# Router products with both halves of the similarity matrix in one matmul, a joining add on VectorE, and a reordering of TensorE work in a slot

A Trainium2 kernel in raw Bass, reviewed for correctness before it was run.

## The reference

~~~python
import numpy as np
import jax
import jax.numpy as jnp
def _softmax(x, axis=-1):
    return jax.nn.softmax(x, axis=axis)
def _gelu(x):
    return jax.nn.gelu(x, approximate=True)
def _silu(x):
    return jax.nn.silu(x)
def _sigmoid(x):
    return jax.nn.sigmoid(x)
def _layernorm(x, axis=-1, eps=1e-05):
    m = jnp.mean(x, axis=axis, keepdims=True)
    v = jnp.var(x, axis=axis, keepdims=True)
    return (x - m) / jnp.sqrt(v + eps)
def _scatter_add(tgt, idx, src, axis=0):
    return tgt.at[idx].add(src)
def _segment_sum(src, seg, n):
    return jax.ops.segment_sum(src, seg, n)
kernel_name = 'mk_adaln_ffn_d1_seqx_r2_9ae607'
def setup_inputs(seed: int=0):
    np.random.seed(seed)
    _w = jnp.asarray
    def _rec_inputs():
        import jax
        import jax.numpy as jnp
        _rk = jax.random.key(seed)
        x = -0.0003929 + 0.9999 * jax.random.normal(jax.random.fold_in(_rk, 1), (64, 128, 512), jnp.float32)
        _lenS = 128 - jax.random.randint(jax.random.fold_in(_rk, 7), (64,), 0, max(1, 128 // 4) + 1, jnp.int32)
        _lenS2 = 128 - jax.random.randint(jax.random.fold_in(_rk, 8), (64,), 0, max(1, 128 // 4) + 1, jnp.int32)
        itok_B_0_2 = jax.random.randint(jax.random.fold_in(_rk, 11), (64,), 0, 3, jnp.int32)
        return (x, itok_B_0_2)
    x, itok_B_0_2 = _rec_inputs()
    def _L0_cond_setup():
        import jax, jax.numpy as jnp
        import numpy as np
        NEG_INF = -1e+30
        key = jax.random.key(seed)
        k1, k2, k3, k4, k5 = jax.random.split(key, 5)
        B, S, D, A = (16, 512, 512, 128)
        hidden = jax.random.normal(k1, (B, S, D), dtype=jnp.float32)
        W1 = jax.random.normal(k2, (D, A), dtype=jnp.float32) / np.sqrt(D)
        b1 = jax.random.normal(k3, (A,), dtype=jnp.float32) * 0.01
        v = jax.random.normal(k4, (A,), dtype=jnp.float32) / np.sqrt(A)
        prompt_type_ids = jax.random.randint(k5, (B,), 0, 3, dtype=jnp.int32)
        return {'hidden': hidden, 'W1': W1, 'b1': b1, 'v': v, 'prompt_type_ids': prompt_type_ids}
    _L0_cond_all = _L0_cond_setup()
    _L0_cond_in = {k: v for k, v in _L0_cond_all.items() if k in ('W1', 'b1', 'v')}
    del _L0_cond_all
    def _L0_ffn_setup():
        import jax, jax.numpy as jnp
        import numpy as np
        B, T, C, D = (2, 2048, 512, 128)
        E = 8
        MIN_E = 2
        EPS = 1e-12
        NEG = -1000000000.0
        def _xavier(key, shape, fan_in, fan_out):
            bound = (6.0 / (fan_in + fan_out)) ** 0.5
            return jax.random.uniform(key, shape, jnp.float32, -bound, bound)
        def _forward(hidden_states, sim_matrix, gates, q_proj, k_proj, v_proj, o_proj):
            b, t, c = hidden_states.shape
            x = hidden_states.reshape(b * t, c)
            xn = x / jnp.maximum(jnp.linalg.norm(x, axis=-1, keepdims=True), EPS)
            sn = sim_matrix / jnp.maximum(jnp.linalg.norm(sim_matrix, axis=0, keepdims=True), EPS)
            logits = xn @ sn - jax.nn.sigmoid(gates)
            gated = jax.nn.relu(logits)
            mask = (gated > 0).astype(logits.dtype)
            inactive = jnp.sum(mask, axis=1) == 0
            top_idx = jax.lax.top_k(logits, MIN_E)[1]
            n = mask.shape[0]
            fb = jnp.zeros_like(mask).at[jnp.arange(n)[:, None], top_idx].set(1.0)
            mask = jnp.where(inactive[:, None] & (fb > 0), 1.0, mask)
            masked_logits = jnp.where(mask > 0, gated, NEG)
            routing_weights = jax.nn.softmax(masked_logits, axis=-1)
            m = jax.lax.stop_gradient(mask)
            q = jnp.einsum('tc,ecd,te->td', x, q_proj, m)
            k = jnp.einsum('tc,ecd,te->td', x, k_proj, m)
            v = jnp.einsum('tc,ecd,te->td', x, v_proj, m)
            qh = q.reshape(b, t, D)
            kh = k.reshape(b, t, D)
            vh = v.reshape(b, t, D)
            scores = jnp.einsum('bqd,bkd->bqk', qh, kh) / jnp.sqrt(jnp.asarray(D, qh.dtype))
            causal = jnp.tril(jnp.ones((t, t), bool))
            scores = jnp.where(causal, scores, jnp.finfo(scores.dtype).min)
            attn = jax.nn.softmax(scores, axis=-1)
            attn_out = jnp.einsum('bqk,bkd->bqd', attn, vh).reshape(b * t, D)
            final = jnp.einsum('td,edc,te->tc', attn_out, o_proj, m * routing_weights)
            return final.reshape(b, t, c)
        key = jax.random.key(seed)
        k = jax.random.split(key, 6)
        hidden_states = jax.random.normal(k[0], (B, T, C), jnp.float32)
        sim_matrix = jax.random.normal(k[1], (C, E), jnp.float32)
        gates = jnp.zeros((E,), jnp.float32)
        q_proj = _xavier(k[2], (E, C, D), C, D)
        k_proj = _xavier(k[3], (E, C, D), C, D)
        v_proj = _xavier(k[4], (E, C, D), C, D)
        o_proj = _xavier(k[5], (E, D, C), D, C)
        return dict(hidden_states=hidden_states, sim_matrix=sim_matrix, gates=gates, q_proj=q_proj, k_proj=k_proj, v_proj=v_proj, o_proj=o_proj)
    _L0_ffn_all = _L0_ffn_setup()
    _L0_ffn_in = {k: v for k, v in _L0_ffn_all.items() if k in ('sim_matrix', 'gates', 'q_proj', 'k_proj', 'v_proj', 'o_proj')}
    del _L0_ffn_all
    return {'x': x, 'itok_B_0_2': itok_B_0_2, 'L0_cond_W1': _L0_cond_in['W1'], 'L0_cond_b1': _L0_cond_in['b1'], 'L0_cond_v': _L0_cond_in['v'], 'L0_ffn_sim_matrix': _L0_ffn_in['sim_matrix'], 'L0_ffn_gates': _L0_ffn_in['gates'], 'L0_ffn_q_proj': _L0_ffn_in['q_proj'], 'L0_ffn_k_proj': _L0_ffn_in['k_proj'], 'L0_ffn_v_proj': _L0_ffn_in['v_proj'], 'L0_ffn_o_proj': _L0_ffn_in['o_proj']}
def reference(x, itok_B_0_2, L0_cond_W1, L0_cond_b1, L0_cond_v, L0_ffn_sim_matrix, L0_ffn_gates, L0_ffn_q_proj, L0_ffn_k_proj, L0_ffn_v_proj, L0_ffn_o_proj):
    import jax
    import jax.numpy as jnp
    def _L0_cond_ref(hidden, W1, b1, v, prompt_type_ids):
        import jax, jax.numpy as jnp
        import numpy as np
        NEG_INF = -1e+30
        B, S, D = hidden.shape
        attn_in = jnp.tanh(jnp.einsum('bsd,da->bsa', hidden, W1) + b1)
        scores = jnp.einsum('bsa,a->bs', attn_in, v)
        idx = jnp.arange(S)
        j = idx[:, None]
        l = idx[None, :]
        prefix_m = l <= j
        postfix_m = l >= j
        cloze_m = l != j
        pt = prompt_type_ids[:, None, None]
        mask = jnp.where(pt == 0, prefix_m[None], jnp.where(pt == 1, postfix_m[None], cloze_m[None]))
        masked_scores = jnp.where(mask, scores[:, None, :], NEG_INF)
        p = jax.nn.softmax(masked_scores, axis=-1)
        cnt = jnp.sum(mask, axis=-1).astype(hidden.dtype)
        pooled = jnp.einsum('bjl,bld->bjd', p, hidden) / cnt[..., None]
        return pooled
    def _L0_ffn_ref(hidden_states, sim_matrix, gates, q_proj, k_proj, v_proj, o_proj):
        import jax, jax.numpy as jnp
        import numpy as np
        B, T, C, D = (2, 2048, 512, 128)
        E = 8
        MIN_E = 2
        EPS = 1e-12
        NEG = -1000000000.0
        def _xavier(key, shape, fan_in, fan_out):
            bound = (6.0 / (fan_in + fan_out)) ** 0.5
            return jax.random.uniform(key, shape, jnp.float32, -bound, bound)
        def _forward(hidden_states, sim_matrix, gates, q_proj, k_proj, v_proj, o_proj):
            b, t, c = hidden_states.shape
            x = hidden_states.reshape(b * t, c)
            xn = x / jnp.maximum(jnp.linalg.norm(x, axis=-1, keepdims=True), EPS)
            sn = sim_matrix / jnp.maximum(jnp.linalg.norm(sim_matrix, axis=0, keepdims=True), EPS)
            logits = xn @ sn - jax.nn.sigmoid(gates)
            gated = jax.nn.relu(logits)
            mask = (gated > 0).astype(logits.dtype)
            inactive = jnp.sum(mask, axis=1) == 0
            top_idx = jax.lax.top_k(logits, MIN_E)[1]
            n = mask.shape[0]
            fb = jnp.zeros_like(mask).at[jnp.arange(n)[:, None], top_idx].set(1.0)
            mask = jnp.where(inactive[:, None] & (fb > 0), 1.0, mask)
            masked_logits = jnp.where(mask > 0, gated, NEG)
            routing_weights = jax.nn.softmax(masked_logits, axis=-1)
            m = jax.lax.stop_gradient(mask)
            q = jnp.einsum('tc,ecd,te->td', x, q_proj, m)
            k = jnp.einsum('tc,ecd,te->td', x, k_proj, m)
            v = jnp.einsum('tc,ecd,te->td', x, v_proj, m)
            qh = q.reshape(b, t, D)
            kh = k.reshape(b, t, D)
            vh = v.reshape(b, t, D)
            scores = jnp.einsum('bqd,bkd->bqk', qh, kh) / jnp.sqrt(jnp.asarray(D, qh.dtype))
            causal = jnp.tril(jnp.ones((t, t), bool))
            scores = jnp.where(causal, scores, jnp.finfo(scores.dtype).min)
            attn = jax.nn.softmax(scores, axis=-1)
            attn_out = jnp.einsum('bqk,bkd->bqd', attn, vh).reshape(b * t, D)
            final = jnp.einsum('td,edc,te->tc', attn_out, o_proj, m * routing_weights)
            return final.reshape(b, t, c)
        return _forward(hidden_states, sim_matrix, gates, q_proj, k_proj, v_proj, o_proj)
    x = x + _L0_ffn_ref(_L0_cond_ref(x, L0_cond_W1, L0_cond_b1, L0_cond_v, itok_B_0_2), L0_ffn_sim_matrix, L0_ffn_gates, L0_ffn_q_proj, L0_ffn_k_proj, L0_ffn_v_proj, L0_ffn_o_proj)
    return x
_drawn_inputs = setup_inputs
def setup_inputs(seed=0):
    import zlib
    import numpy as np
    out = dict(_drawn_inputs(seed))
    spreads = {'L0_ffn_gates': (0.0, 0.1)}
    factors = {'L0_cond_b1': 64.0, 'L0_ffn_q_proj': 3.636, 'L0_ffn_k_proj': 3.983}
    for name, (base, spread) in spreads.items():
        noise = np.random.default_rng([zlib.crc32(name.encode()), seed]).standard_normal(out[name].shape)
        drawn = base * np.exp(spread * noise) if base else spread * noise
        out[name] = jnp.asarray(drawn.astype(out[name].dtype))
    for name, factor in factors.items():
        out[name] = (out[name] * factor).astype(out[name].dtype)
    return out
~~~

## The kernel before

This version passed the check below.

Parts that the change does not touch are left out, as marked.

~~~python
import concourse.bass as bass
from concourse import mybir
from contextlib import ExitStack
class Tile:
    RING = 6
    def __init__(self, lap, c):
        self.lap, self.c = lap, c
    def back(self, d):
        return Tile(self.lap, self.c - d)
    @property
    def n(self):
        return self.lap * self.RING + self.c
    def slot(self, ring):
        return self.c % ring
    def turn(self, ring):
        return self.lap * (self.RING // ring) + self.c // ring
def routed_ffn_kernel(nc: bass.Bass, x, itok, W1, b1, v, sim, gates, wq, wk, wv, wo, out):
    fp32, fp16, i32 = mybir.dt.float32, mybir.dt.float16, mybir.dt.int32
    bf16 = mybir.dt.bfloat16
    ALU = mybir.AluOpType
    ACT = mybir.ActivationFunctionType
    AX = mybir.AxisListType
    B, S, C = x.shape
    P = 128
    A = W1.shape[1]
    E = sim.shape[1]
    D = wq.shape[2]
    NC = C // P
    D3 = 3 * D
    assert S == P and A == P and D == P
    EPS = 1e-12
    NEG = -1e30
    OFF = 1e9
    SX = 16.0
    SW = 64.0
    SA = 64.0
    ISQ = float(D) ** -0.5
    LAGS = (0, 1, 1, 2, 3, 4)
    LAG_M, LAG_A, LAG_O = LAGS[2], LAGS[4], LAGS[5]
    LOOP_FROM = Tile.RING + LAG_O + (B - LAG_O) % Tile.RING
    LAPS = (B - LOOP_FROM) // Tile.RING
    XR = Tile.RING
    assert XR == LAG_O + 2
    ctx = ExitStack()
    with ctx:
        def sb(name, shape, dt=fp32):
            return ctx.enter_context(nc.sbuf_tensor(name, shape, dt))
        def pb(name, shape, dt=fp32):
            return ctx.enter_context(nc.psum_tensor(name, shape, dt))
        def sem(name):
            return ctx.enter_context(nc.semaphore(name))
        ident = sb("ident", [P, P])
        ident16 = sb("ident16", [P, P], fp16)
        ones = sb("ones", [P, P])
        after_j = sb("after_j", [P, S])
        before_j = sb("before_j", [P, S])
        at_j = sb("at_j", [P, S])
        tie = sb("tie", [P, E, E])
        half = sb("half", [P, 1])
        j_int = sb("j_int", [P, 1], i32)
        counts = sb("counts", [P, 3])
        itok_sb = sb("itok_sb", [P, B], i32)
        NT = 5
        kinds = sb("kinds", [P, B, NT])
        kinds_tmp = sb("kinds_tmp", [P, B])
        W1_raw = sb("W1_raw", [P, NC, A])
        W1_hi = sb("W1_hi", [P, NC, A], fp16)
        W1_lo = sb("W1_lo", [P, NC, A], fp16)
        b1_sb = sb("b1_sb", [P, 1])
        v_sb = sb("v_sb", [P, 1])
        v_wide = sb("v_wide", [P, P])
        sim_sb = sb("sim_sb", [P, NC, E])
        sim_sq = sb("sim_sq", [P, NC, E])
        sim_norm = sb("sim_norm", [P, E])
        sim_hi = sb("sim_hi", [P, NC, E], fp16)
        sim_lo = sb("sim_lo", [P, NC, E], fp16)
        halves = sb("halves", [P, E])
        bit_e = sb("bit_e", [P, E])
        ones16 = sb("ones16", [P, P], fp16)
        ones_bf = sb("ones_bf", [P, 1], bf16)
        zeros16 = sb("zeros16", [P, C], fp16)
        sig = sb("sig", [P, E])
        WR = 3
        w_raw = sb("w_raw", [P, WR, NC * D3])
        wo_raw = sb("wo_raw", [P, WR, C])
        w_hi = sb("w_hi", [P, E, NC, D3], fp16)
        w_lo = sb("w_lo", [P, E, NC, D3], fp16)
        wo_hi = sb("wo_hi", [P, E, C], fp16)
        wo_lo = sb("wo_lo", [P, E, C], fp16)
        x_sb = sb("x_sb", [P, XR, C])
        kind = sb("kind", [P, XR, NT])
        bias = sb("bias", [P, 2, S])
        bias_tmp = sb("bias_tmp", [P, S])
        xT_hi = sb("xT_hi", [P, NC, S], fp16)
        xT_lo = sb("xT_lo", [P, NC, S], fp16)
        h_sb = sb("h_sb", [P, S])
        s1 = sb("s1", [P, S])
        m1 = sb("m1", [P, 1])
        p1 = sb("p1", [P, S])
        sum1 = sb("sum1", [P, 2])
        p1T = sb("p1T", [P, S])
        PR = 3
        pool_hl = sb("pool_hl", [P, PR, 2, NC * S], fp16)
        pool_sq = sb("pool_sq", [P, NC, S])
        sq_hi = sb("sq_hi", [P, NC, S], bf16)
        sq_lo = sb("sq_lo", [P, NC, S], bf16)
        lg = sb("lg", [P, E + 1])
        norm = sb("norm", [P, 4])
        logit = sb("logit", [P, E])
        diff = sb("diff", [P, E, E])
        beats = sb("beats", [P, E, E])
        rank = sb("rank", [P, E])
        top2 = sb("top2", [P, E])
        positive = sb("positive", [P, E])
        best = sb("best", [P, 3])
        gated = sb("gated", [P, E])
        masked = sb("masked", [P, E])
        rexp = sb("rexp", [P, E])
        rsum = sb("rsum", [P, 2])
        rw = sb("rw", [P, E])
        route = sb("route", [P, XR, 3, E], fp16)
        active = sb("active", [P, E])
        active_bits = sb("active_bits", [P, XR], i32)
        mask_wide = sb("mask_wide", [P, E, S], fp16)
        pooled_e = sb("pooled_e", [P, 2, E, 2, NC * S], fp16)
        qkv = sb("qkv", [P, D3])
        qkT = sb("qkT", [P, 2, S])
# ... lines 128 to 133 left out
        ao_e = sb("ao_e", [P, E, S])
        ao_hi = sb("ao_hi", [P, 2, E, S], fp16)
        ao_lo = sb("ao_lo", [P, 2, E, S], fp16)
        y_sb = sb("y_sb", [P, 2, C])
        ps_tall = pb("ps_tall", [P, NC, S])
        ps_front = pb("ps_front", [P, 512])
        ps_attn = pb("ps_attn", [P, 512])
        ps_qkv = [pb(f"ps_qkv{i}", [P, 512]) for i in range(2)]
# ... lines 142 to 214 left out
        SMALL_DMAS = 6
        WEIGHT_PARTS = E // LAGS[3]
# ... lines 217 to 232 left out
        def _(sp):
            sp.dma_start(W1_raw[:], W1.rearrange("(c p) a -> p c a", p=P)).then_inc(small_in, 16)
            sp.dma_start(x_sb[:, 0, :], x[0, :, :]).then_inc(x_in[0], 16)
            sp.dma_start(sim_sb[:], sim.rearrange("(c p) e -> p c e", p=P)).then_inc(small_in, 16)
            sp.dma_start(b1_sb[:], b1.rearrange("(a o) -> a o", o=1)).then_inc(small_in, 16)
            sp.dma_start(v_sb[:], v.rearrange("(a o) -> a o", o=1)).then_inc(small_in, 16)
# ... lines 239 to 264 left out
        def _(pool):
# ... lines 266 to 285 left out
            link(pool.affine_select(out=tie[:], in_=tie[:], compare_op=ALU.is_ge, fill=-1e-37, base=0,
                                    pattern=[[-1, E], [1, E]], channel_multiplier=0))
            link(pool.memset(half[:], 0.5))
            link(pool.memset(halves[:], 0.5))
            for e in range(E):
                last = pool.memset(bit_e[:, e:e + 1], float(2 ** e))
            link(last)
            link(pool.memset(ones16[:], 1.0))
            link(pool.memset(zeros16[:], 0.0))
            link(pool.memset(ones_bf[:], 1.0))
            pool.iota(j_int[:], pattern=[[0, 1]], base=0, channel_multiplier=1).then_inc(consts_ready, 1)
            pool.wait_ge(sim_ss_copied, 1)
            pool.tensor_tensor(out=sim_norm[:], in0=sim_norm[:], in1=halves[:], op=ALU.pow).then_inc(sim_norm_ready, 1)
            pool.wait_ge(kinds_ready, 1)
            BIAS_STEPS = 5
            def slot(F, R, M, Q, A_, O):
                if R is not None:
                    pool.wait_ge(lg_copied, R.n + 1)
                    pool.tensor_tensor(out=norm[:, 0:1], in0=lg[:, E:E + 1], in1=half[:], op=ALU.pow)\
                        .then_inc(norm_ready, 1)
                if F is None:
                    return
                kcol = kind[:, F.slot(XR), :]
                count = [0]
                def link(ins):
                    count[0] += 1
                    ins.then_inc(pool_steps, 1)
                    pool.wait_ge(pool_steps, F.n * BIAS_STEPS + count[0])
                after(pool, qkv_copied, F.n + 1 - XR)
                link(pool.tensor_copy(kcol, kinds[:, bass.ds(F.n, 1), :].rearrange("p o t -> p (o t)")))
                after(pool, max1_ready, F.n - 1)
                b = bias[:, F.slot(2), :]
                link(pool.tensor_tensor(out=b, in0=after_j[:], in1=kcol[:, 0:1].broadcast_to([P, S]), op=ALU.mult))
                link(pool.tensor_tensor(out=bias_tmp[:], in0=before_j[:], in1=kcol[:, 1:2].broadcast_to([P, S]), op=ALU.mult))
                link(pool.tensor_tensor(out=b, in0=b, in1=bias_tmp[:], op=ALU.add))
                link(pool.tensor_tensor(out=bias_tmp[:], in0=at_j[:], in1=kcol[:, 2:3].broadcast_to([P, S]), op=ALU.mult))
                pool.tensor_tensor(out=b, in0=b, in1=bias_tmp[:], op=ALU.add).then_inc(bias_ready, 1)
                assert count[0] == BIAS_STEPS
                pool.wait_ge(sq_hi_ready, F.n + 1)
                pool.tensor_tensor(out=sq_lo[:], in0=pool_sq[:], in1=sq_hi[:], op=ALU.subtract).then_inc(sq_split, 1)
            slots(pool, slot)
        @block.scalar
        def _(act):
# ... lines 329 to 340 left out
            def slot(F, R, M, Q, A_, O):
# ... lines 342 to 345 left out
                if F is not None:
                    act.wait_ge(h_ready, F.n + 1)
                    act.activation(h_sb[:], ps_front[:, 0:S], ACT.Tanh, bias=b1_sb[:], scale=1.0 / (SX * SW))\
                        .then_inc(tanh_done, 1)
                if A_ is not None:
# ... lines 351 to 372 left out
                if F is not None:
                    act.wait_ge(p1T_ready, F.n + 1)
                    act.activation(p1T[:], ps_front[:, 0:S], ACT.Copy).then_inc(p1T_copied, 1)
                if A_ is not None:
                    act.wait_ge(p2T_ready, A_.n + 1)
                    act.activation(p2T[:], ps_attn[:, 0:S], ACT.Copy).then_inc(p2T_copied, 1)
                weight_part(Q, F, 3)
                if F is not None:
# ... lines 381 to 387 left out
                    act.wait_ge(pool_sq_ready, F.n + 1)
                    act.activation(sq_hi[:], pool_sq[:], ACT.Copy).then_inc(sq_hi_ready, 1)
                if A_ is not None:
                    act.wait_ge(ao_ready, A_.n + 1)
# ... lines 392 to 400 left out
        def _(dve):
# ... lines 402 to 406 left out
            dve.wait_ge(small_in, 16 * SMALL_DMAS)
            dve.tensor_tensor(out=sim_sq[:], in0=sim_sb[:], in1=sim_sb[:], op=ALU.mult).then_inc(sim_sq_ready, 1)
            dve.wait_ge(W1_hi_ready, 1)
            dve.scalar_tensor_tensor(out=W1_lo[:], in0=W1_raw[:], scalar=SW, in1=W1_hi[:], op0=ALU.mult,
                                     op1=ALU.subtract)
            dve.wait_ge(consts_ready, 1)
            dve.tensor_scalar(v_wide[:], ones[:], v_sb[:], None, ALU.mult)
            link(dve.tensor_copy(counts[:, 0:1], j_int[:]))
            link(dve.tensor_scalar(counts[:, 1:2], counts[:, 0:1], -1.0, float(S), ALU.mult, ALU.add))
            link(dve.tensor_scalar(counts[:, 0:1], counts[:, 0:1], 1.0, None, ALU.add))
            link(dve.memset(counts[:, 2:3], float(S - 1)))
            link(dve.reciprocal(counts[:], counts[:]))
            link(dve.tensor_copy(kinds_tmp[:], itok_sb[:]))
            link(dve.tensor_scalar(kinds[:, :, 0], kinds_tmp[:], 0.0, None, ALU.is_equal))
            link(dve.tensor_scalar(kinds[:, :, 1], kinds_tmp[:], 1.0, None, ALU.is_equal))
            link(dve.tensor_tensor(out=kinds[:, :, 2], in0=kinds[:, :, 0], in1=kinds[:, :, 1], op=ALU.add))
            link(dve.tensor_scalar(kinds[:, :, 2], kinds[:, :, 2], -1.0, 1.0, ALU.mult, ALU.add))
            link(dve.tensor_scalar(kinds[:, :, 3], kinds[:, :, 0], counts[:, 0:1], None, ALU.mult))
            link(dve.scalar_tensor_tensor(out=kinds_tmp[:], in0=kinds[:, :, 1], scalar=counts[:, 1:2],
                                          in1=kinds[:, :, 3], op0=ALU.mult, op1=ALU.add))
            link(dve.scalar_tensor_tensor(out=kinds[:, :, 3], in0=kinds[:, :, 2], scalar=counts[:, 2:3],
                                          in1=kinds_tmp[:], op0=ALU.mult, op1=ALU.add))
            dve.tensor_scalar(kinds[:, :, 4], kinds[:, :, 3], 1.0 / (SX * SW), None, ALU.mult)\
               .then_inc(kinds_ready, 1)
            dve.wait_ge(sim_ss_ready, 1)
            dve.tensor_copy(sim_norm[:], ps_front[:, 0:E]).then_inc(sim_ss_copied, 1)
            dve.wait_ge(sim_norm_ready, 1)
            link(dve.tensor_scalar(sim_norm[:], sim_norm[:], EPS, None, ALU.max))
            link(dve.reciprocal(sim_norm[:], sim_norm[:]))
            for c in range(NC):
                last = dve.tensor_tensor(out=sim_sb[:, c, :], in0=sim_sb[:, c, :], in1=sim_norm[:], op=ALU.mult)
            link(last)
            link(dve.tensor_scalar(sim_sb[:], sim_sb[:], SW, None, ALU.mult))
            link(dve.tensor_copy(sim_hi[:], sim_sb[:]))
            link(dve.tensor_tensor(out=sim_lo[:], in0=sim_sb[:], in1=sim_hi[:], op=ALU.subtract))
            dve.wait_ge(gate_exp_ready, 1)
            link(dve.tensor_scalar(sig[:], sig[:], 1.0, None, ALU.add))
            dve.reciprocal(sig[:], sig[:]).then_inc(setup_done, 1)
            dve.wait_ge(setup_done, 1)
            def weight_low(e):
                dve.wait_ge(w_hi_ready, e + 1)
                dve.scalar_tensor_tensor(out=w_lo[:, e, :, :].rearrange("p c n -> p (c n)"),
                                         in0=w_raw[:, e % WR, :], scalar=SW,
                                         in1=w_hi[:, e, :, :].rearrange("p c n -> p (c n)"),
                                         op0=ALU.mult, op1=ALU.subtract)
                dve.scalar_tensor_tensor(out=wo_lo[:, e, :], in0=wo_raw[:, e % WR, :], scalar=SW,
                                         in1=wo_hi[:, e, :], op0=ALU.mult, op1=ALU.subtract).then_inc(w_split, 1)
            def weight_part(Q, F, part):
                if Q is None and F is not None:
                    weight_low(F.n * WEIGHT_PARTS + part)
            FRONT_STEPS, ATTN_STEPS, BIT_STEPS, ROUTE_STEPS = 2, 2, 1, 11
            class Steps:
                def __init__(self, semaphore, tile, per_tile):
                    self.semaphore, self.tile, self.per_tile, self.count = semaphore, tile, per_tile, 0
                def mark(self, ins):
                    self.count += 1
                    assert self.count <= self.per_tile
                    ins.then_inc(self.semaphore, 1)
                def wait(self):
                    dve.wait_ge(self.semaphore, self.tile.n * self.per_tile + self.count)
            def mask_experts(M, first, end):
                if M is None:
                    return
                for e in range(first, end):
                    if e == 0:
                        dve.wait_ge(mask_copied, M.n + 1)
# ... lines 473 to 478 left out
            def expert_bits(M):
                if M is None:
                    return
                steps = Steps(bit_steps, M, BIT_STEPS)
                dve.wait_ge(counts_ready, M.n + 1)
                steps.mark(dve.scalar_tensor_tensor(out=active[:], in0=ps_front[:, 0:E], scalar=0.5, in1=bit_e[:],
                                                    op0=ALU.is_gt, op1=ALU.mult))
                steps.wait()
                with nc.allow_low_precision("small integers"):
                    dve.tensor_reduce(out=active_bits[:, M.slot(XR):M.slot(XR) + 1], in_=active[:], axis=AX.X,
                                      op=ALU.add).then_inc(bits_ready, 1)
            def xT_low(F):
                dve.wait_ge(xT_hi_ready, F.n + 1)
                dve.scalar_tensor_tensor(out=xT_lo[:], in0=ps_tall[:], scalar=SX, in1=xT_hi[:],
                                         op0=ALU.mult, op1=ALU.subtract).then_inc(xT_split, 1)
            def masked_scores(F, A_):
                if F is not None:
                    front = Steps(front_steps, F, FRONT_STEPS)
                    dve.wait_ge(score_ready, F.n + 1)
                    dve.wait_ge(bias_ready, F.n + 1)
                    front.mark(dve.tensor_tensor(out=s1[:], in0=ps_front[:, 0:S], in1=bias[:, F.slot(2), :],
                                                 op=ALU.add))
                if A_ is not None:
                    attn = Steps(attn_steps, A_, ATTN_STEPS)
# ... lines 503 to 513 left out
            def normalise(F, A_):
                if F is not None:
                    front = Steps(front_steps, F, FRONT_STEPS)
                    front.count = 1
                    dve.wait_ge(exp1_done, F.n + 1)
                    front.mark(dve.reciprocal(sum1[:, 1:2], sum1[:, 0:1]))
                if A_ is not None:
                    attn = Steps(attn_steps, A_, ATTN_STEPS)
                    attn.count = 1
                    dve.wait_ge(exp2_done, A_.n + 1)
                    attn.mark(dve.reciprocal(sum2[:, 1:2], sum2[:, 0:1]))
                if F is not None:
                    front.wait()
# ... lines 527 to 530 left out
            def pooled_low(F):
                dve.wait_ge(pool_sq_ready, F.n + 1)
                dve.scalar_tensor_tensor(out=pool_hl[:, F.slot(PR), 1, :],
                                         in0=ps_tall[:].rearrange("p c s -> p (c s)"), scalar=SX,
                                         in1=pool_hl[:, F.slot(PR), 0, :], op0=ALU.mult, op1=ALU.subtract)\
                   .then_inc(pool_split, 1)
            def weighted_attention(A_):
# ... lines 538 to 542 left out
            def weighted_low(A_):
                dve.wait_ge(ao_hi_ready, A_.n + 1)
                dve.tensor_tensor(out=ao_lo[:, A_.slot(2), :, :], in0=ao_e[:], in1=ao_hi[:, A_.slot(2), :, :],
                                  op=ALU.subtract).then_inc(ao_split, 1)
            def add_x(O):
                dve.wait_ge(out_ready, O.n + 1)
                after(dve, y_stored[O.slot(2)], 16 * O.turn(2))
                dve.scalar_tensor_tensor(out=y_sb[:, O.slot(2), :], in0=ps_out[:], scalar=1.0 / (SA * SW),
                                         in1=x_sb[:, O.slot(XR), :], op0=ALU.mult, op1=ALU.add)\
                   .then_inc(y_ready, 1)
            class Router:
                def __init__(self, R):
                    self.R = R
                    self.steps = Steps(route_steps, R, ROUTE_STEPS)
                    self.mask, self.w_hi, self.w_lo = (route[:, R.slot(XR), i, :] for i in range(3))
                def take_products(self):
                    dve.wait_ge(lg_ready, self.R.n + 1)
                    dve.tensor_copy(lg[:], ps_front[:, 0:E + 1]).then_inc(lg_copied, 1)
                def guarded_norm(self):
                    dve.wait_ge(norm_ready, self.R.n + 1)
                    self.steps.mark(dve.tensor_scalar(norm[:, 1:2], norm[:, 0:1], kind[:, self.R.slot(XR), 3:4], EPS,
                                                      ALU.mult, ALU.max))
                def inverse_norm(self):
                    self.steps.wait()
                    self.steps.mark(dve.reciprocal(norm[:, 2:3], norm[:, 1:2]))
                def logit_scale(self):
                    self.steps.wait()
                    self.steps.mark(dve.tensor_scalar(norm[:, 3:4], norm[:, 2:3], kind[:, self.R.slot(XR), 4:5], None,
                                                      ALU.mult))
                def logits(self):
                    self.steps.wait()
                    self.steps.mark(dve.scalar_tensor_tensor(out=logit[:], in0=lg[:, 0:E], scalar=norm[:, 3:4],
                                                             in1=sig[:], op0=ALU.mult, op1=ALU.subtract))
                def differences(self):
                    self.steps.wait()
                    dve.tensor_tensor(out=diff[:],
                                      in0=logit[:].rearrange("p (o e) -> p o e", o=1).broadcast_to([P, E, E]),
                                      in1=logit[:].rearrange("p (e o) -> p e o", o=1).broadcast_to([P, E, E]),
                                      op=ALU.subtract)
                    dve.tensor_scalar(positive[:], logit[:], 0.0, None, ALU.is_gt)
                    self.steps.mark(dve.tensor_reduce(out=best[:, 0:1], in_=logit[:], axis=AX.X, op=ALU.max))
                def comparisons(self):
                    self.steps.wait()
                    dve.tensor_tensor(out=beats[:], in0=diff[:], in1=tie[:], op=ALU.is_gt)
                    dve.tensor_scalar(best[:, 2:3], best[:, 0:1], -1.0, 0.0, ALU.mult, ALU.min)
                    self.steps.mark(dve.tensor_scalar(best[:, 1:2], best[:, 0:1], 0.0, None, ALU.is_le))
                def ranks(self):
                    self.steps.wait()
                    self.steps.mark(dve.tensor_reduce(out=rank[:], in_=beats[:], axis=AX.X, op=ALU.add))
                def two_best(self):
                    self.steps.wait()
                    self.steps.mark(dve.tensor_scalar(top2[:], rank[:], 2.0, best[:, 1:2], ALU.is_lt, ALU.mult))
                def set_mask(self):
                    self.steps.wait()
                    dve.tensor_tensor(out=self.mask, in0=top2[:], in1=positive[:], op=ALU.max)\
                       .then_inc(chosen_ready, 1)
                def gate(self):
                    dve.wait_ge(chosen_ready, self.R.n + 1)
                    dve.scalar_tensor_tensor(out=gated[:], in0=logit[:], scalar=0.0, in1=self.mask,
                                             op0=ALU.max, op1=ALU.mult)
                    self.steps.mark(dve.tensor_scalar(masked[:], self.mask, -1.0, OFF, ALU.add, ALU.mult))
                def masked_logits(self):
                    self.steps.wait()
                    dve.tensor_tensor(out=masked[:], in0=masked[:], in1=gated[:], op=ALU.add)\
                       .then_inc(masked_ready, 1)
                def inverse_sum(self):
                    dve.wait_ge(rexp_done, self.R.n + 1)
                    self.steps.mark(dve.reciprocal(rsum[:, 1:2], rsum[:, 0:1]))
                def weights(self):
                    self.steps.wait()
                    dve.tensor_scalar(rw[:], rexp[:], rsum[:, 1:2], SA, ALU.mult, ALU.mult)
                    self.steps.mark(dve.tensor_scalar(self.w_hi, rexp[:], rsum[:, 1:2], SA, ALU.mult, ALU.mult))
                def weights_low(self):
                    self.steps.wait()
                    dve.tensor_tensor(out=self.w_lo, in0=rw[:], in1=self.w_hi, op=ALU.subtract)\
                       .then_inc(route_ready, 1)
                    assert self.steps.count == ROUTE_STEPS
            def slot(F, R, M, Q, A_, O):
                def run(step, tile):
                    if tile is not None:
                        step(tile)
                router = Router(R) if R is not None else None
                def route_step(step):
                    if router is not None:
                        step(router)
                run(xT_low, F)
                route_step(Router.take_products)
                weight_part(Q, F, 0)
                mask_experts(Q, 6, 7)
                route_step(Router.guarded_norm)
                mask_experts(Q, 7, 8)
                for step in (Router.inverse_norm, Router.logit_scale, Router.logits, Router.differences,
                             Router.comparisons, Router.ranks, Router.two_best, Router.set_mask, Router.gate,
                             Router.masked_logits):
                    route_step(step)
                masked_scores(F, A_)
                route_step(Router.inverse_sum)
                normalise(F, A_)
                route_step(Router.weights)
                weight_part(Q, F, 1)
                weight_part(Q, F, 2)
                mask_experts(M, 0, 1)
                route_step(Router.weights_low)
                mask_experts(M, 1, 6)
                weight_part(Q, F, 3)
                run(pooled_low, F)
                run(expert_bits, M)
                run(weighted_attention, A_)
                run(add_x, O)
                run(weighted_low, A_)
            slots(dve, slot)
        @block.tensor
        def _(pe):
            pe.wait_ge(consts_ready, 1)
            pe.wait_ge(sim_sq_ready, 1)
            for c in range(NC):
                last = pe.matmul(ps_front[:, 0:E], ones[:], sim_sq[:, c, :], start=(c == 0), stop=(c == NC - 1))
            last.then_inc(sim_ss_ready, 1)
            pe.wait_ge(setup_done, 1)
            def transpose_x(F):
                after(pe, pool_split, F.n)
                pe.wait_ge(x_in[F.slot(XR)], 16 * F.turn(XR) + 16)
                for c in range(NC):
                    last = pe.transpose(ps_tall[:, c, :], x_sb[:, F.slot(XR), c * P:(c + 1) * P], ident[:])
                last.then_inc(xT_ready, 1)
            def split_products(psum, pairs, semaphore):
                for i, (left, right) in enumerate(pairs):
                    last = pe.matmul(psum, left, right, start=(i == 0), stop=(i == len(pairs) - 1))
                last.then_inc(semaphore, 1)
            def hidden(F):
                after(pe, lg_copied, F.n)
                pe.wait_ge(xT_split, F.n + 1)
                split_products(ps_front[:, 0:S],
                               [(w[:, c, :], t[:, c, :]) for c in range(NC)
                                for w, t in ((W1_hi, xT_hi), (W1_hi, xT_lo), (W1_lo, xT_hi))], h_ready)
            def scores(F):
                pe.wait_ge(tanh_done, F.n + 1)
                pe.matmul(ps_front[:, 0:S], v_wide[:], h_sb[:], start=True, stop=True).then_inc(score_ready, 1)
            def transpose_p1(F):
                pe.wait_ge(p1_ready, F.n + 1)
                pe.transpose(ps_front[:, 0:S], p1[:], ident[:]).then_inc(p1T_ready, 1)
            def pooling(F):
                pe.wait_ge(p1T_copied, F.n + 1)
                for c in range(NC):
                    last = pe.matmul(ps_tall[:, c, :], x_sb[:, F.slot(XR), c * P:(c + 1) * P], p1T[:],
                                     start=True, stop=True)
                last.then_inc(pool_ready, 1)
            def router_products(R):
                pe.wait_ge(pool_split, R.n + 1)
                pe.wait_ge(sq_split, R.n + 1)
                after(pe, bits_ready, R.n)
                hi = pool_hl[:, R.slot(PR), 0, :].rearrange("p (c s) -> p c s", c=NC)
                lo = pool_hl[:, R.slot(PR), 1, :].rearrange("p (c s) -> p c s", c=NC)
                pairs = [(a[:, c, :], b[:, c, :]) for c in range(NC)
                         for a, b in ((hi, sim_hi), (hi, sim_lo), (lo, sim_hi))]
                for i, (a, b) in enumerate(pairs):
                    pe.matmul(ps_front[:, 0:E], a, b, start=(i == 0), stop=(i == len(pairs) - 1))
                for c in range(NC):
                    pe.matmul(ps_front[:, E:E + 1], sq_hi[:, c, :], ones_bf[:], start=(c == 0), stop=False)
                    last = pe.matmul(ps_front[:, E:E + 1], sq_lo[:, c, :], ones_bf[:], start=False, stop=(c == NC - 1))
                last.then_inc(lg_ready, 1)
            def widen_mask(M):
                pe.wait_ge(chosen_ready, M.n + 1)
                after(pe, ao_e_ready, M.n - (LAG_A - LAG_M))
                for e in range(E):
                    last = pe.matmul(ps_wide[:, e // 4, (e % 4) * S:(e % 4 + 1) * S],
                                     route[:, M.slot(XR), 0, e:e + 1].broadcast_to([P, P]), ident16[:],
                                     start=True, stop=True)
                last.then_inc(mask_ready, 1)
            def count_tokens(M, F):
                if F is not None:
                    pe.wait_ge(p1T_copied, F.n + 1)
                pe.matmul(ps_front[:, 0:E], ones16[:], route[:, M.slot(XR), 0, :], start=True, stop=True)\
                  .then_inc(counts_ready, 1)
            def widen_weights(A_, M):
# ... lines 718 to 720 left out
                for e in range(E):
                    for h in (1, 2):
                        last = pe.matmul(ps_wide[:, e // 4, (e % 4) * S:(e % 4 + 1) * S],
                                         route[:, A_.slot(XR), h, e:e + 1].broadcast_to([P, P]), ident16[:],
                                         start=(h == 1), stop=(h == 2))
                last.then_inc(weight_wide_ready, 1)
            def load_bits(tile):
                pe.wait_ge(bits_ready, tile.n + 1)
                pe.sem_inc(bits_seen, 1)
                return pe.value_load(active_bits[0:1, tile.slot(XR):tile.slot(XR) + 1])
            def close_bank(psum, semaphore):
                pe.matmul(psum[:, 0:2], zeros16[:, 0:P], zeros16[:, 0:2], start=False, stop=True).then_inc(semaphore, 1)
            def sum_products(psum, products, e, bits):
                if e == 0:
                    pe.matmul(psum, *products[0], start=True, stop=False)
                    products = products[1:]
                with pe.If((bits & (1 << e)) != 0):
                    for a, b in products:
                        pe.matmul(psum, a, b, start=False, stop=False)
            def qkv_expert(Q, e, bits):
                pe.wait_ge(pooled_e_ready, Q.n * E + e + 1)
# ... lines 742 to 744 left out
                for c in range(NC):
                    hi = pooled_e[:, Q.slot(2), e, 0, c * S:(c + 1) * S]
                    lo = pooled_e[:, Q.slot(2), e, 1, c * S:(c + 1) * S]
                    products += [(a, b[:, e, c, :]) for a, b in ((hi, w_hi), (hi, w_lo), (lo, w_hi))]
                sum_products(ps_qkv[Q.slot(2)][:, 0:D3], products, e, bits)
            def transpose_qk(A_):
# ... lines 751 to 762 left out
            def out_expert(O, e, bits):
                if e == 0:
                    pe.wait_ge(ao_split, O.n + 1)
                    after(pe, y_ready, O.n)
                hi, lo = ao_hi[:, O.slot(2), e, :], ao_lo[:, O.slot(2), e, :]
                sum_products(ps_out[:], [(a, b[:, e, :]) for a, b in ((hi, wo_hi), (hi, wo_lo), (lo, wo_hi))],
                             e, bits)
            def slot(F, R, M, Q, A_, O):
                def q(*experts):
                    for e in experts if Q is not None else ():
                        qkv_expert(Q, e, q_bits)
                def o(*experts):
                    for e in experts if O is not None else ():
                        out_expert(O, e, o_bits)
                def run(step, tile, *more):
                    if tile is not None:
                        step(tile, *more)
                if O is not None:
                    o_bits = load_bits(O)
                run(transpose_x, F)
                run(router_products, R)
                if Q is not None:
                    q_bits = load_bits(Q)
                q(0, 1)
                o(0, 1)
                run(hidden, F)
                run(transpose_qk, A_)
                q(2)
                o(2)
                run(scores, F)
                run(attention_scores, A_)
                run(widen_mask, M)
                q(3, 4)
                o(3)
                run(transpose_p1, F)
                run(transpose_p2, A_)
                run(widen_weights, A_, M)
                o(4, 5)
                run(pooling, F)
                run(attention_output, A_)
                run(count_tokens, M, F)
                o(6, 7)
                if O is not None:
                    close_bank(ps_out[:], out_ready)
                q(5, 6, 7)
                if Q is not None:
                    close_bank(ps_qkv[Q.slot(2)][:, 0:D3], qkv_ready)
            slots(pe, slot)
_INS = ['x', 'itok_B_0_2', 'L0_cond_W1', 'L0_cond_b1', 'L0_cond_v', 'L0_ffn_sim_matrix', 'L0_ffn_gates',
        'L0_ffn_q_proj', 'L0_ffn_k_proj', 'L0_ffn_v_proj', 'L0_ffn_o_proj']
def kernel(**inputs):
    import numpy as _np
    import concourse.bacc as _bacc
    from concourse import mybir as _mybir
    from concourse.bass_utils import run_bass_kernel_spmd as _run
    nc = _bacc.Bacc("TRN2", target_bir_lowering=False, num_devices=1)
    arrays, args = {}, []
    for name in _INS:
        a = _np.ascontiguousarray(inputs[name])
        arrays[f"in_{name}_dram"] = a
        args.append(nc.dram_tensor(f"in_{name}_dram", a.shape, _mybir.dt.from_np(a.dtype), kind="ExternalInput").ap())
    shape = inputs['x'].shape
    args.append(nc.dram_tensor("out_0_dram", shape, _mybir.dt.float32, kind="ExternalOutput").ap())
# ... lines 826 to 829 left out
~~~

## The change

The router multiplies the high half of the pooled tile by the high and low halves of the similarity matrix. The two halves now sit side by side in `sim_hl`, so one 16-column matmul per chunk replaces two 8-column ones, and four matmuls per tile are saved. VectorE copies 17 columns out of PSUM and adds the two partial logits into `lg_sum` while GpSimd takes the square root of the norm column. On TensorE, the load of the Q tile's expert bits moves ahead of the router products, and output expert 4 moves ahead of the transposes, to fill waiting time.

~~~diff
--- before.py
+++ after.py
@@ -71,10 +71,9 @@
         v_wide = sb("v_wide", [P, P])
         sim_sb = sb("sim_sb", [P, NC, E])
         sim_sq = sb("sim_sq", [P, NC, E])
         sim_norm = sb("sim_norm", [P, E])
-        sim_hi = sb("sim_hi", [P, NC, E], fp16)
-        sim_lo = sb("sim_lo", [P, NC, E], fp16)
+        sim_hl = sb("sim_hl", [P, NC, 2, E], fp16)
         halves = sb("halves", [P, E])
         bit_e = sb("bit_e", [P, E])
         ones16 = sb("ones16", [P, P], fp16)
         ones_bf = sb("ones_bf", [P, 1], bf16)
@@ -103,9 +102,10 @@
         pool_hl = sb("pool_hl", [P, PR, 2, NC * S], fp16)
         pool_sq = sb("pool_sq", [P, NC, S])
         sq_hi = sb("sq_hi", [P, NC, S], bf16)
         sq_lo = sb("sq_lo", [P, NC, S], bf16)
-        lg = sb("lg", [P, E + 1])
+        lg = sb("lg", [P, 2 * E + 1])
+        lg_sum = sb("lg_sum", [P, E])
         norm = sb("norm", [P, 4])
         logit = sb("logit", [P, E])
         diff = sb("diff", [P, E, E])
         beats = sb("beats", [P, E, E])
@@ -300,9 +300,9 @@
             BIAS_STEPS = 5
             def slot(F, R, M, Q, A_, O):
                 if R is not None:
                     pool.wait_ge(lg_copied, R.n + 1)
-                    pool.tensor_tensor(out=norm[:, 0:1], in0=lg[:, E:E + 1], in1=half[:], op=ALU.pow)\
+                    pool.tensor_tensor(out=norm[:, 0:1], in0=lg[:, 2 * E:2 * E + 1], in1=half[:], op=ALU.pow)\
                         .then_inc(norm_ready, 1)
                 if F is None:
                     return
                 kcol = kind[:, F.slot(XR), :]
@@ -436,10 +436,10 @@
             for c in range(NC):
                 last = dve.tensor_tensor(out=sim_sb[:, c, :], in0=sim_sb[:, c, :], in1=sim_norm[:], op=ALU.mult)
             link(last)
             link(dve.tensor_scalar(sim_sb[:], sim_sb[:], SW, None, ALU.mult))
-            link(dve.tensor_copy(sim_hi[:], sim_sb[:]))
-            link(dve.tensor_tensor(out=sim_lo[:], in0=sim_sb[:], in1=sim_hi[:], op=ALU.subtract))
+            link(dve.tensor_copy(sim_hl[:, :, 0, :], sim_sb[:]))
+            link(dve.tensor_tensor(out=sim_hl[:, :, 1, :], in0=sim_sb[:], in1=sim_hl[:, :, 0, :], op=ALU.subtract))
             dve.wait_ge(gate_exp_ready, 1)
             link(dve.tensor_scalar(sig[:], sig[:], 1.0, None, ALU.add))
             dve.reciprocal(sig[:], sig[:]).then_inc(setup_done, 1)
             dve.wait_ge(setup_done, 1)
@@ -453,9 +453,9 @@
                                          in1=wo_hi[:, e, :], op0=ALU.mult, op1=ALU.subtract).then_inc(w_split, 1)
             def weight_part(Q, F, part):
                 if Q is None and F is not None:
                     weight_low(F.n * WEIGHT_PARTS + part)
-            FRONT_STEPS, ATTN_STEPS, BIT_STEPS, ROUTE_STEPS = 2, 2, 1, 11
+            FRONT_STEPS, ATTN_STEPS, BIT_STEPS, ROUTE_STEPS = 2, 2, 1, 12
             class Steps:
                 def __init__(self, semaphore, tile, per_tile):
                     self.semaphore, self.tile, self.per_tile, self.count = semaphore, tile, per_tile, 0
                 def mark(self, ins):
@@ -556,9 +556,12 @@
                     self.steps = Steps(route_steps, R, ROUTE_STEPS)
                     self.mask, self.w_hi, self.w_lo = (route[:, R.slot(XR), i, :] for i in range(3))
                 def take_products(self):
                     dve.wait_ge(lg_ready, self.R.n + 1)
-                    dve.tensor_copy(lg[:], ps_front[:, 0:E + 1]).then_inc(lg_copied, 1)
+                    dve.tensor_copy(lg[:], ps_front[:, 0:2 * E + 1]).then_inc(lg_copied, 1)
+                def join_parts(self):
+                    dve.wait_ge(lg_copied, self.R.n + 1)
+                    self.steps.mark(dve.tensor_tensor(out=lg_sum[:], in0=lg[:, 0:E], in1=lg[:, E:2 * E], op=ALU.add))
                 def guarded_norm(self):
                     dve.wait_ge(norm_ready, self.R.n + 1)
                     self.steps.mark(dve.tensor_scalar(norm[:, 1:2], norm[:, 0:1], kind[:, self.R.slot(XR), 3:4], EPS,
                                                       ALU.mult, ALU.max))
@@ -570,9 +573,9 @@
                     self.steps.mark(dve.tensor_scalar(norm[:, 3:4], norm[:, 2:3], kind[:, self.R.slot(XR), 4:5], None,
                                                       ALU.mult))
                 def logits(self):
                     self.steps.wait()
-                    self.steps.mark(dve.scalar_tensor_tensor(out=logit[:], in0=lg[:, 0:E], scalar=norm[:, 3:4],
+                    self.steps.mark(dve.scalar_tensor_tensor(out=logit[:], in0=lg_sum[:], scalar=norm[:, 3:4],
                                                              in1=sig[:], op0=ALU.mult, op1=ALU.subtract))
                 def differences(self):
                     self.steps.wait()
                     dve.tensor_tensor(out=diff[:],
@@ -628,8 +631,9 @@
                 run(xT_low, F)
                 route_step(Router.take_products)
                 weight_part(Q, F, 0)
                 mask_experts(Q, 6, 7)
+                route_step(Router.join_parts)
                 route_step(Router.guarded_norm)
                 mask_experts(Q, 7, 8)
                 for step in (Router.inverse_norm, Router.logit_scale, Router.logits, Router.differences,
                              Router.comparisons, Router.ranks, Router.two_best, Router.set_mask, Router.gate,
@@ -692,15 +696,16 @@
                 pe.wait_ge(sq_split, R.n + 1)
                 after(pe, bits_ready, R.n)
                 hi = pool_hl[:, R.slot(PR), 0, :].rearrange("p (c s) -> p c s", c=NC)
                 lo = pool_hl[:, R.slot(PR), 1, :].rearrange("p (c s) -> p c s", c=NC)
-                pairs = [(a[:, c, :], b[:, c, :]) for c in range(NC)
-                         for a, b in ((hi, sim_hi), (hi, sim_lo), (lo, sim_hi))]
-                for i, (a, b) in enumerate(pairs):
-                    pe.matmul(ps_front[:, 0:E], a, b, start=(i == 0), stop=(i == len(pairs) - 1))
                 for c in range(NC):
-                    pe.matmul(ps_front[:, E:E + 1], sq_hi[:, c, :], ones_bf[:], start=(c == 0), stop=False)
-                    last = pe.matmul(ps_front[:, E:E + 1], sq_lo[:, c, :], ones_bf[:], start=False, stop=(c == NC - 1))
+                    pe.matmul(ps_front[:, 0:2 * E], hi[:, c, :], sim_hl[:, c, :, :].rearrange("p h e -> p (h e)"),
+                              start=(c == 0), stop=False)
+                    pe.matmul(ps_front[:, 0:E], lo[:, c, :], sim_hl[:, c, 0, :], start=False, stop=(c == NC - 1))
+                for c in range(NC):
+                    pe.matmul(ps_front[:, 2 * E:2 * E + 1], sq_hi[:, c, :], ones_bf[:], start=(c == 0), stop=False)
+                    last = pe.matmul(ps_front[:, 2 * E:2 * E + 1], sq_lo[:, c, :], ones_bf[:], start=False,
+                                     stop=(c == NC - 1))
                 last.then_inc(lg_ready, 1)
             def widen_mask(M):
                 pe.wait_ge(chosen_ready, M.n + 1)
                 after(pe, ao_e_ready, M.n - (LAG_A - LAG_M))
@@ -779,11 +784,11 @@
                         step(tile, *more)
                 if O is not None:
                     o_bits = load_bits(O)
                 run(transpose_x, F)
-                run(router_products, R)
                 if Q is not None:
                     q_bits = load_bits(Q)
+                run(router_products, R)
                 q(0, 1)
                 o(0, 1)
                 run(hidden, F)
                 run(transpose_qk, A_)
@@ -792,13 +797,13 @@
                 run(scores, F)
                 run(attention_scores, A_)
                 run(widen_mask, M)
                 q(3, 4)
-                o(3)
+                o(3, 4)
                 run(transpose_p1, F)
                 run(transpose_p2, A_)
                 run(widen_weights, A_, M)
-                o(4, 5)
+                o(5)
                 run(pooling, F)
                 run(attention_output, A_)
                 run(count_tokens, M, F)
                 o(6, 7)
~~~

## The check

The check is the build for the chip, then a run in the instruction-level simulator with its race detector on. The run must end, and the outputs must be finite and agree with the reference within bounds. The ways it can end:

A. it passes
B. a data race: two accesses to the same memory (SBUF, PSUM or DRAM) that nothing orders, a PSUM bank conflict among them
C. a semaphore race: a wait that different increments can meet, or an increment or clear that is not ordered with a wait and can change what the wait sees
D. deadlock or hang: instructions wait on each other for ever, whether the build finds the cycle, the simulator stops, or the run times out
E. NaN or inf turns up in an output or on the way
F. wrong values: finite, but they differ from the reference by more than the check allows
G. a read of memory that was never written or still holds another tile's data, or an access out of bounds
H. the build refuses the kernel: no space, an operand or instruction that the hardware rules do not allow, or a check of the builder such as low-precision accumulation
I. the chip stops the program with an error

## The review, before the run

**PSUM accumulation in `ps_front`, the place that deserves the least trust.** The c=0 matmul writes columns 0:16 with `start=True`. That clears the bank's written bits and sets those 16 columns. Each `lo` matmul then adds onto 0:8, and the chunks c=1..3 add onto 0:16, so no column is accumulated before it has been overwritten once.

The last `stop` covers only 0:8, so columns 8:16 never see a `stop` of their own. The version that passed already relies on a partial stop: `close_bank` stops `psum[:, 0:2]`, and all of `ps_out[:]` is read afterwards.

The squares then start a group at column 16 with `start=True`. By the Trainium skill's PSUM page this clears bits over the bank but not data, so the sums in 0:16 survive. The old code did the same at column 8. Nothing accumulates onto 0:16 afterwards.

**Bank ownership.** Before the router products, `after(pe, bits_ready, R.n)` orders the DVE read of the token counts. After them, `hidden` waits `after(pe, lg_copied, F.n)`, and the wider copy still carries that increment. No new engine reads the bank.

**`lg` and `lg_sum`.**
- `join_parts` waits `lg_copied` at R.n + 1, which closes the same-engine read after write.
- GpSimd reads column `2 * E`, the column the squares now fill, after the same semaphore.
- The next overwrite of `lg` follows DVE's `norm_ready` wait, which covers GpSimd's read, and the `route_steps` waits, which cover DVE's own read.
- `logits` reads `lg_sum` after `inverse_norm` has waited for two marks, `join_parts` and `guarded_norm`.
- The next write of `lg_sum` comes after `differences` waited for `logits`.

**Counts.** The marks are join, guarded norm, inverse norm, scale, logits, differences, comparisons, ranks, two best, gate, inverse sum and weights: 12. `ROUTE_STEPS` is 12, and `Steps.wait` scales by `per_tile`, so tile 63 ends at 768 in the unrolled and looped slots alike. Two marks are in flight together only before the wait for count 2, which needs both. No wait asks for count 1.

**`load_bits(Q)` earlier.** In slot s, Q is tile s−2 and R is tile s−1. The wait is `bits_ready` ≥ s−1, exactly the value `router_products` already demanded. DVE produces it in slot s−1 from that slot's `count_tokens`, which TensorE has already issued. No cycle appears. The O load still precedes the Q load, so the `bits_seen` order is unchanged. The ring of six columns in `active_bits` is not rewritten until tile Q.n + 6.

**Expert 4 earlier.** `out_expert` waits only at e = 0, for `ao_split` and the previous `y_ready`. Moving e = 4 past the transposes adds no wait and stays inside the open `ps_out` group. `close_bank` still comes after expert 7, and all eight experts run once.

**Layout and setup.** `sim_hl[:, c, :, :]` is contiguous as (h e), so the rearrange gives a [128, 16] moving operand. The column order is high then low, which matches `lg[:, 0:E]` and `lg[:, E:2 * E]`. Both writes go through `link`, and TensorE waits `setup_done`. `lg` is [P, 17], and the copy fills all of it.

**Numerics.** The same three products are summed in fp32, with hi·lo joined at the end. The scale is unchanged. Only rounding order differs, so a flip of a near tie in the top-2 ranking is possible but improbable: gaps near 1e-7 among 8192 tokens are rare, and one flip reaches few outputs.

**Deadlock.** DVE's join needs only its own increment, and `guarded_norm` still needs only GpSimd, which waits on `lg_copied`.

Chances: A 0.90, B 0.02, C 0.01, D 0.02, E 0.005, F 0.02, G 0.005, H 0.015, I 0.005.

Forecast: A

## The result

The version passed the check.

## Why

The forecast was right. The change touches a shared PSUM bank, a same-engine hand-over, a step count and the order of TensorE work, and each has a line that carries it.

**Two column groups in one bank.** `ps_front[:, 0:2 * E]` is opened by the c=0 matmul with `start=(c == 0)`, which covers all 16 columns. The later `lo` matmuls into `0:E` and the later `hi` matmuls into `0:2 * E` therefore add to columns already written. The squares' group starts at column 16 and clears written-bits for the whole bank, but only after the last logit matmul, and the data stays. Interleaving the two `for c in range(NC)` loops would break this. On a chip, the squares' start at c=0 would clear the bits of columns 0 to 15, and the c=1 product would overwrite the c=0 sum: finite, wrong logits.

Within `router_products`, columns 8 to 15 get no matmul with `stop` true. The version before already read all of `ps_out` after `close_bank` had stopped two columns, and this one passed as well.

**The new add on VectorE.** `join_parts` reads what `take_products` wrote earlier in the slot, on the same engine, with other VectorE work between. The line `dve.wait_ge(lg_copied, self.R.n + 1)` orders the two. The Trainium skill's VectorE page reports stale reads between two consecutive operations with no semaphore. It says that one operation between removed them, and that AWS's compiler still treats a same-engine read after write as needing a semaphore. Dropping the wait would leave the read with no shown wait for the write. `lg_sum` reaches `logits` through the wait in `inverse_norm`, which needs both the join's mark and the guarded norm's.

**Step counts.** Twelve instructions are marked per tile and `ROUTE_STEPS` is 12. Leaving it at 11 would have stopped the build at `assert self.count <= self.per_tile`.

**The moved column.** The squares go to `2 * E`, the copy takes `0:2 * E + 1`, and GpSimd reads `lg[:, 2 * E:2 * E + 1]`. A reader left at `E:E + 1` would have taken a partial logit, possibly negative, into the square root.

**TensorE order.** R trails F by one tile and Q by two, so R.n = Q.n + 1. `load_bits` waits `bits_ready` at Q.n + 1, and `router_products` waits it at R.n: the same number. Exchanging the two creates no new dependence. Output expert 4 has no wait of its own; the waits stand under `if e == 0`, so the move places expert 4's matmuls ahead of the transposes and `widen_weights`, inside the open group, and leaves the order of additions into `ps_out` unchanged.

**What is not settled.** No run with a wait removed or the loops interleaved is shown; those outcomes are not run. The body of `after` is left out, so its safety rests on the pass. The margin by which the outputs agreed is not shown, nor whether the reordering made the kernel faster.

## On a chip

No chip run is shown. The two column groups rely on a start clearing written-bits but not data, which the Trainium skill's PSUM page reports as measured on trn2. The new rounding order of the logits, and with it any routing decision that lies close to a threshold, remains to be checked on a chip.

## The review in hindsight

The deciding step was tracing the written-bits through `router_products` in issue order: 16 columns opened at once, additions only onto opened columns, and the squares' start only after the last logit matmul. The listing of twelve marks against `ROUTE_STEPS`, and the finding that the two exchanged TensorE waits on `bits_ready` ask for the same value, closed the hang suspicions with numbers.

There is a real gap in the numerics paragraph. It considers only "a flip of a near tie in the top-2 ranking". The code multiplies the top-2 result by `best[:, 1:2]`, which is 1 only where the best logit is at most zero, so that ranking matters only for tokens with no positive logit. The commoner decision is `dve.tensor_scalar(positive[:], logit[:], 0.0, None, ALU.is_gt)`, taken for all 8192 × 8 = 65,536 logits, and it too can flip when rounding order changes. The conclusion held, but the review did not weigh this larger exposure, and its figure for gaps "near 1e-7" was not derived from the inputs.

## What to carry to other kernels

When several accumulation groups share a PSUM bank, list the matmuls in issue order and check that no start falls between the first and last accumulating matmul of another group. When a result is split and rejoined, follow the moved column through every reader, on every engine, and see that a wait that covers the write, its own or an earlier one, or an explicit drain stands before a new same-engine read on VectorE. When an instruction joins a counted chain, recount the marks against the per-tile constant. When two waiting steps trade places, compare the semaphore values they ask for.
